# A change to a kernel

A Trainium2 kernel in raw Bass. Each change is traced through the code before it is run; then its result is given, and at the end why.

## The inputs

From the reference program:

~~~python
kernel_name = 'mk_xattn_ffn_d1_seqx_r8_78fb73'
~~~

The reference program's inputs, by name, type and shape:

~~~text
x: float32 [4, 256, 256]
itok_BxS_13_99985: int32 [4, 256]
ctx_2048: float32 [4, 256, 256]
L0_ffn_gate_w: float32 [1024, 256]
L0_ffn_gate_b: float32 [1024]
L0_ffn_val_w: float32 [1024, 256]
L0_ffn_val_b: float32 [1024]
L0_ffn_out_w: float32 [256, 1024]
L0_ffn_out_b: float32 [256]
~~~

## The kernel

This version passes the check below. Parts that the changes do not touch are left out, as marked.

~~~python
from contextlib import ExitStack
import numpy as np
import concourse.bass as bass
from concourse import mybir
ALU = mybir.AluOpType
ACT = mybir.ActivationFunctionType
AXIS_X = mybir.AxisListType.X
F32 = mybir.dt.float32
F32R = mybir.dt.float32r
BF16 = mybir.dt.bfloat16
I32 = mybir.dt.int32
P = 128
TOKENS, D = 1024, 256
E, F = 4, 256
HIDDEN = 4 * D
VOCAB = 12500
PER_EXPERT = VOCAB // E
TILES = TOKENS // P
GROUPS = 2
GT = TILES // GROUPS
GN = GT * P
KD = D // P
KH = HIDDEN // P
# ... lines 24 to 29 stand in the diff
CLIP = 1e-5
QMAX = 127.0
# ... lines 32 to 34 left out
def build(nc, x, ids, ctx_t, gate_t, val_t, out_t, gate_b, val_b, out_b, eye, out):
    with ExitStack() as stack:
        def sb(name, shape, dt):
            return stack.enter_context(nc.sbuf_tensor(name, shape, dt))
        def sem(name):
            return stack.enter_context(nc.semaphore(name))
        x_sb = sb("x_sb", [P, TILES, D], F32)
# ... lines 42 to 45 left out
        ctx_sb = sb("ctx_sb", [P, E, KD, F], F32)
        ctx_hi = sb("ctx_hi", [P, E, KD, F], F32R)
        ctx_lo = sb("ctx_lo", [P, E, KD, F], F32R)
        ge = sb("ge", [P, E - 1, TOKENS], BF16)
        mask = sb("mask", [P, E - 1, TOKENS], BF16)
        minus_half = sb("minus_half", [P, GT], F32)
        stats = sb("stats", [P, TILES, 6], F32)
        mean_var = sb("mean_var", [P, TILES, 2], F32)
        var_eps = sb("var_eps", [P, TILES], F32)
        rstd = sb("rstd", [P, TILES], F32)
        shift = sb("shift", [P, TILES], F32)
        shift2 = sb("shift2", [P, TILES], F32)
# ... lines 58 to 68 stand in the diff
        gamma = sb("gamma", [P, 3], F32)
        half = sb("half", [P, 3], F32)
        neg_half = sb("neg_half", [P, 3], F32)
# ... lines 72 to 82 stand in the diff
        x1b = sb("x1b", [P, TILES, D], F32)
        stats2 = sb("stats2", [P, TILES, 6], F32)
        mean_var2 = sb("mean_var2", [P, TILES, 2], F32)
        var_eps2 = sb("var_eps2", [P, TILES], F32)
# ... lines 87 to 95 left out
        qt = sb("qt", [P, TILES, KD + 1, P], BF16)
        gate_act = sb("gate_act", [P, 2, HIDDEN], F32)
        hid = sb("hid", [P, 2, HIDDEN], F32)
# ... lines 99 to 101 left out
        deq_out = sb("deq_out", [P, TILES], F32)
        hid_q = sb("hid_q", [P, 2, HIDDEN], BF16)
# ... lines 104 to 113 stand in the diff
        gamma_ps = [bank[7][:, i:i + 1] for i in range(3)]
        x_in = [sem(f"x_in{i}") for i in range(3)]
        ids_in = sem("ids_in")
        eye_in = sem("eye_in")
        ctx_in = [sem(f"ctx_in{e}") for e in range(E)]
        w_in = [sem(f"w_in{i}") for i in range(3)]
        bias_in = sem("bias_in")
# ... lines 121 to 126 left out
        shift_made = sem("shift_made")
        shift2_made = sem("shift2_made")
        deq_out_made = sem("deq_out_made")
        ln_chain = sem("ln_chain")
        var_ready = sem("var_ready")
        rstd_made = sem("rstd_made")
        h_made = sem("h_made")
        ht_done = sem("ht_done")
# ... lines 135 to 141 stand in the diff
        gu_made = sem("gu_made")
        gu_hi_made = sem("gu_hi_made")
        gu_lo_made = sem("gu_lo_made")
        y_done = sem("y_done")
        abs_summed = sem("abs_summed")
        w_total = sem("w_total")
        gamma_chain = sem("gamma_chain")
        gamma_made = sem("gamma_made")
        above_made = sem("above_made")
        w_q_made = sem("w_q_made")
        bias_chain = sem("bias_chain")
        bias_parts = sem("bias_parts")
        bias_placed = sem("bias_placed")
        x1_made = sem("x1_made")
        x1b_made = sem("x1b_made")
        var2_ready = sem("var2_ready")
# ... lines 158 to 172 left out
        hid_rounded = sem("hid_rounded")
        hid_q_made = sem("hid_q_made")
# ... lines 175 to 181 stand in the diff
        def in_group(g):
            return slice(g * GT, (g + 1) * GT)
        def flat(ap):
            return ap.rearrange("p a b -> p (a b)")
        block = stack.enter_context(nc.Block())
        @block.sync
        def _(sp):
            sp.dma_start(x_sb[:, 0:2, :], x_v[:, 0:2, :]).then_inc(x_in[0], 16)
            sp.dma_start(x_sb[:, 2:4, :], x_v[:, 2:4, :]).then_inc(x_in[1], 16)
# ... lines 191 to 214 stand in the diff
        def _(pool):
            pool.memset(minus_half[:, :], -0.5).then_inc(consts, 1)
            pool.memset(ones[:, :], 1.0).then_inc(consts, 1)
            pool.memset(bias_rows[:, :], 0.0).then_inc(consts, 1)
            def make_rstd(first, count, variance, result, ready, need, made):
                pool.wait_ge(ready, need)
# ... lines 221 to 231 stand in the diff
                pool.tensor_scalar(h2[:, j, :], h2[:, j, :], scale_x[:, j:j + 1], ROUND,
                                   ALU.mult, ALU.add).then_inc(h2_rounded, 1)
            def make_q(j):
                pool.wait_ge(h2_rounded, j + 1)
                pool.wait_ge(consts, 4)
                pool.tensor_scalar(q_ext[:, j, 0:D], h2[:, j, :], -ROUND, 1.0,
                                   ALU.add, ALU.mult).then_inc(q_made, 1)
            pool.wait_ge(consts, 1)
            make_rstd(0, 2, var_eps, rstd, var_ready, 1, rstd_made)
            make_rstd(2, 2, var_eps, rstd, var_ready, 2, rstd_made)
# ... lines 242 to 247 stand in the diff
                if e == 0:
                    pool.wait_ge(mask0_made, 1)
                elif e < E - 1:
# ... lines 251 to 270 stand in the diff
                pool.tensor_scalar(hid[:, j % 2, :], hid[:, j % 2, :], scale_h[:, j:j + 1], ROUND,
                                   ALU.mult, ALU.add).then_inc(hid_rounded, 1)
                pool.wait_ge(hid_rounded, j + 1)
                if j >= 2:
# ... lines 275 to 288 stand in the diff
            def split_ctx(e):
                act.wait_ge(ctx_in[e], 16)
                act.activation(ctx_hi[:, e, :, :], ctx_sb[:, e, :, :], ACT.Copy).then_inc(ctx_hi_made, 1)
            def split_ht(g, k):
                act.wait_ge(ht_done, KD * g + k + 1)
                act.activation(ht_hi[:, k, g * GN:(g + 1) * GN], ht_ps[k], ACT.Copy).then_inc(ht_hi_made, 1)
            def sum_weights(i, c):
                act.wait_ge(w_in[i], 16)
                if i + c:
                    act.wait_ge(abs_summed, 2 * i + c)
                act.activation(w_abs[:, :], w_sb[:, i, c * 1024:(c + 1) * 1024], ACT.Abs,
                               accum_out=w_sum[:, i, c:c + 1]).then_inc(abs_summed, 1)
            def norm(j, source, rs, sh, target, made):
                act.activation(target[:, j, :], source[:, j, :], ACT.Identity, scale=rs[:, j:j + 1],
                               bias=sh[:, j:j + 1]).then_inc(made, 1)
            def copy_qt(g, b):
                act.wait_ge(qt_done, 2 * g + b + 1)
                j = g * GT + 2 * b
                act.activation(qt[:, j:j + 2, :, :].rearrange("p j k t -> p (j k t)"),
                               flat(qt_ps[b]), ACT.Copy).then_inc(qt_made, 1)
            split_ctx(0)
            split_ctx(1)
            split_ht(0, 0)
            split_ht(0, 1)
# ... lines 313 to 350 stand in the diff
                        act.wait_ge(gv_done, CH * j + c + 1)
                        act.wait_ge(deq_made, j // GT + 1)
                        if j >= 2:
                            act.wait_ge(hid_made, CH * (j - 2) + c + 1)
                        act.activation(gate_act[:, j % 2, c * 512:(c + 1) * 512], gv_ps[2 * c], ACT.Silu,
                                       scale=deq[:, j, 0:1]).then_inc(gate_made, 1)
                    if c == 0 and j >= 2:
                        m = j - 2
                        act.wait_ge(hidt_done, m + 1)
# ... lines 360 to 368 stand in the diff
                        norm(t, x1, rstd2, shift2, h2, h2_made)
        @block.vector
        def _(dve):
            count = {"ln": 0}
# ... lines 373 to 379 stand in the diff
                before = count["ln"]
                for i, j in enumerate(tiles):
                    dve.wait_ge(ln_chain, before - len(tiles) + i + 1)
                    dve.bn_aggr(mv[:, j, :], st[:, j, :]).then_inc(ln_chain, 1)
                count["ln"] += len(tiles)
                dve.wait_ge(ln_chain, count["ln"])
                tiles = slice(tiles[0], tiles[-1] + 1)
                dve.tensor_scalar(ve[:, tiles], mv[:, tiles, 1], EPS, None, ALU.add).then_inc(ready, 1)
            def shift_of(g, mv, rs, sh, ready, need, made):
                dve.wait_ge(ready, need)
                tiles = in_group(g)
                dve.scalar_tensor_tensor(sh[:, tiles], mv[:, tiles, 0], -1.0, rs[:, tiles],
                                         ALU.mult, ALU.mult).then_inc(made, 1)
            def rest_ht(g, k):
                tokens = slice(g * GN, (g + 1) * GN)
                dve.wait_ge(ht_hi_made, KD * g + k + 1)
                dve.tensor_tensor(ht_lo[:, k, tokens], ht_ps[k], ht_hi[:, k, tokens].bitcast(F32),
                                  ALU.subtract).then_inc(ht_lo_made, 1)
# ... lines 398 to 404 stand in the diff
                                  ALU.is_ge).then_inc(ge_made, 1)
            def make_mask(e):
                dve.wait_ge(ge_made, e + 1)
                dve.tensor_tensor(mask[:, e, :], ge[:, e - 1, :], ge[:, e, :], ALU.subtract).then_inc(mask_made, 1)
            def make_gamma(i):
                dve.wait_ge(w_total, i + 1)
                dve.tensor_scalar(gamma[:, i:i + 1], gamma_ps[i], 1.0 / (HIDDEN * D), CLIP, ALU.mult,
                                  ALU.max).then_inc(gamma_chain, 1)
                dve.wait_ge(gamma_chain, i + 1)
                dve.tensor_scalar(half[:, i:i + 1], gamma[:, i:i + 1], 0.5, None, ALU.mult).then_inc(gamma_made, 1)
                dve.tensor_scalar(neg_half[:, i:i + 1], gamma[:, i:i + 1], -0.5, None, ALU.mult).then_inc(gamma_made, 1)
                dve.reciprocal(inv_gamma[:, i:i + 1], gamma[:, i:i + 1]).then_inc(gamma_made, 1)
            def find_above(i, c):
                dve.wait_ge(gamma_made, 3 * (i + 1))
                if i:
                    dve.wait_ge(w_q_made, 4 * i)
                part = slice(c * 1024, (c + 1) * 1024)
                dve.tensor_scalar(above[:, part], w_sb[:, i, part], half[:, i:i + 1], None,
                                  ALU.is_gt).then_inc(above_made, 1)
            def quantise(i, c):
                part = slice(c * 512, (c + 1) * 512)
                dve.wait_ge(above_made, 2 * i + c // 2 + 1)
                dve.scalar_tensor_tensor(w_q[:, i, part], w_sb[:, i, part], neg_half[:, i:i + 1], above[:, part],
# ... lines 428 to 451 stand in the diff
                dve.tensor_reduce(h2_max[:, tiles], h2[:, tiles, :], AXIS_X, ALU.max,
                                  apply_absolute_value=True).then_inc(scale_chain, 1)
            def scales_x(g):
                tiles = in_group(g)
                c = 7 * g + 2
                dve.wait_ge(scale_chain, c)
                dve.tensor_scalar(step_x[:, tiles], h2_max[:, tiles], CLIP, 1.0 / QMAX, ALU.max,
                                  ALU.mult).then_inc(scale_chain, 1)
                dve.wait_ge(scale_chain, c + 1)
                dve.reciprocal(scale_x[:, tiles], step_x[:, tiles]).then_inc(scale_x_made, 1)
                dve.wait_ge(consts, 4)
                dve.wait_ge(scale_x_made, g + 1)
                def spread(ap, n):
                    return ap[:, tiles].unsqueeze(2).to_broadcast([P, GT, n])
                dve.tensor_copy(q_ext[:, tiles, D:D + 3], spread(scale_x, 3)).then_inc(scale_chain, 1)
                dve.wait_ge(scale_chain, c + 2)
                dve.tensor_tensor(scale_r[:, tiles], scale_x[:, tiles], q_ext[:, tiles, D], ALU.subtract).then_inc(scale_chain, 1)
                dve.wait_ge(scale_chain, c + 3)
                dve.tensor_copy(q_ext[:, tiles, D + 3:D + 5], spread(scale_r, 2)).then_inc(scale_chain, 1)
                dve.wait_ge(scale_chain, c + 4)
                dve.tensor_tensor(scale_r2[:, tiles], scale_r[:, tiles], q_ext[:, tiles, D + 3], ALU.subtract).then_inc(scale_chain, 1)
                dve.wait_ge(scale_chain, c + 5)
                dve.tensor_copy(q_ext[:, tiles, D + 5], scale_r2[:, tiles]).then_inc(coef_made, 1)
                for i in range(2):
                    ins = dve.tensor_scalar(deq[:, tiles, i], step_x[:, tiles], gamma[:, i:i + 1], -1.0, ALU.mult, ALU.mult)
# ... lines 477 to 490 stand in the diff
                dve.wait_ge(x_in[i], 16)
                stats_of(tiles, x_sb, stats)
                variance_of(tiles, stats, mean_var, var_eps, var_ready)
            rest_ctx(0)
            for i, tiles in enumerate((first, second)):
                dve.wait_ge(rstd_made, i + 1)
                for j in tiles:
                    dve.tensor_scalar(h[:, j, :], x_sb[:, j, :], mean_var[:, j, 0:1], rstd[:, j:j + 1],
                                      ALU.subtract, ALU.mult).then_inc(h_made, 1)
# ... lines 500 to 580 stand in the diff
                    if j >= 2:
                        dve.wait_ge(hid_q_made, j - 1)
# ... lines 583 to 590 stand in the diff
                dve.wait_ge(hid_chain, 2 * j + 1)
                dve.tensor_scalar(step_h[:, j:j + 1], hid_max[:, j:j + 1], CLIP, 1.0 / QMAX, ALU.max,
                                  ALU.mult).then_inc(hid_chain, 1)
                dve.wait_ge(hid_chain, 2 * j + 2)
                dve.reciprocal(scale_h[:, j:j + 1], step_h[:, j:j + 1]).then_inc(scale_h_made, 1)
# ... lines 596 to 617 stand in the diff
                        if k == 0:
                            pe.wait_ge(h_made, g * GT + j + 1)
                        last = pe.transpose(ht_ps[k][:, j * P:(j + 1) * P],
                                            h[:, g * GT + j, k * P:(k + 1) * P], ident[:, :])
                    last.then_inc(ht_done, 1)
# ... lines 623 to 630 stand in the diff
                    for k in range(KD):
# ... lines 632 to 641 stand in the diff
                g, e, fb = unit(n)
                first, final = n % GU == 0, n % GU == GU - 1
# ... lines 644 to 658 stand in the diff
                for c in range(2):
                    last = pe.matmul(gamma_ps[i], ones[:, :], w_sum[:, i, c:c + 1], start=(c == 0), stop=(c == 1))
                last.then_inc(w_total, 1)
            def transpose_q(g, b):
                pe.wait_ge(q_made, g * GT + 2 * b + 2)
                pe.wait_ge(coef_made, g + 1)
                pe.wait_ge(ident_made, 1)
                pe.wait_ge(gamma_chain, 3)
                if g:
                    pe.wait_ge(qt_made, 2 * g)
                for j in range(2):
                    for k in range(KD + 1):
                        last = pe.transpose(qt_ps[b][:, j, k * P:(k + 1) * P],
                                            q_ext[:, g * GT + 2 * b + j, k * P:(k + 1) * P], ident_bf[:, :])
                last.then_inc(qt_done, 1)
# ... lines 674 to 685 stand in the diff
                for i in range(2):
                    for k in range(KD):
                        pe.matmul(gv_ps[2 * c + i], qt[:, j, k, :], gate_val[i][:, k, c * 512:(c + 1) * 512],
                                  start=(k == 0), stop=False)
                    last = pe.matmul(gv_ps[2 * c + i], qt[:, j, KD, :],
                                     bias_rows[:, i * HIDDEN + c * 512:i * HIDDEN + (c + 1) * 512],
                                     start=False, stop=True)
# ... lines 693 to 699 stand in the diff
                for k in range(KH):
                    last = pe.transpose(hidt_ps[j % 2][:, k, :], hid_q[:, j % 2, k * P:(k + 1) * P], ident_bf[:, :])
                last.then_inc(hidt_done, 1)
            def output(j):
                if j == 0:
# ... lines 705 to 736 stand in the diff
            for j in range(TILES):
                if j + 2 < TILES:
# ... lines 739 to 746 left out
def kernel(x, itok_BxS_13_99985, ctx_2048, L0_ffn_gate_w, L0_ffn_gate_b, L0_ffn_val_w, L0_ffn_val_b,
# ... lines 748 to 750 left out
    def lay(a):
        return np.ascontiguousarray(a)
    x, ids = np.asarray(x), np.asarray(itok_BxS_13_99985)
    ctx, gate, val, wo = (np.asarray(a) for a in (ctx_2048, L0_ffn_gate_w, L0_ffn_val_w, L0_ffn_out_w))
    arrays = {
        "x": lay(x.reshape(TOKENS, D)),
        "ids": lay(ids.reshape(P, TILES).T).reshape(TOKENS),
        "ctx_t": lay(ctx.transpose(0, 2, 1).reshape(E, KD, P, F).transpose(2, 0, 1, 3)),
# ... lines 759 to 766 stand in the diff
    nc = bacc.Bacc("TRN2", target_bir_lowering=False, num_devices=1)
    args = [nc.dram_tensor(name, a.shape, mybir.dt.from_np(a.dtype), kind="ExternalInput").ap()
            for name, a in arrays.items()]
    out = nc.dram_tensor("out", (TOKENS, D), F32, kind="ExternalOutput").ap()
    build(nc, *args, out)
    r = run_bass_kernel_spmd(nc, [arrays], core_ids=[0])
    return r.results[0]["out"].reshape(x.shape)
~~~

## The check

Each version is built for the chip and then run in the instruction-level simulator with its race detector on. The run must end, and the outputs must be finite and agree with the reference within bounds. A version can fail by a data race, a semaphore race, a deadlock, NaN or inf, wrong values, a read of memory that it has not written, or a refusal by the build. The simulator fills memory that was never written with NaN and refuses most reads of bytes that still belong to an earlier tile.

## Change 1, to the kernel above

~~~diff
--- before.py
+++ after.py
@@ -24,6 +24,9 @@
 FB = F // P
 UNITS = GROUPS * E * FB
 GU = E * FB
+RING = 4
+AHEAD = 3
+BC = 2 * HIDDEN // P
 QCOLS = D + P
 CH = HIDDEN // 512
 EPS = 1e-5
@@ -58,11 +61,9 @@
         h = sb("h", [P, TILES, D], F32)
         ht_hi = sb("ht_hi", [P, KD, TOKENS], F32R)
         ht_lo = sb("ht_lo", [P, KD, TOKENS], F32R)
-        silu = sb("silu", [P, 2, GN], F32)
-        silu_masked = sb("silu_masked", [P, 2, GN], F32)
-        gu = sb("gu", [P, 2, GN], F32)
-        gu_hi = sb("gu_hi", [P, 2, GN], F32R)
-        gu_lo = sb("gu_lo", [P, 2, GN], F32R)
+        gu = sb("gu", [P, RING, GN], F32)
+        gu_hi = sb("gu_hi", [P, RING, GN], F32R)
+        gu_lo = sb("gu_lo", [P, RING, GN], F32R)
         w_sb = sb("w_sb", [P, 3, 2048], F32)
         w_abs = sb("w_abs", [P, 1024], BF16)
         w_sum = sb("w_sum", [P, 3, 2], F32)
@@ -72,11 +73,11 @@
         inv_gamma = sb("inv_gamma", [P, 3], F32)
         above = sb("above", [P, 2048], BF16)
         w_q = sb("w_q", [P, 3, 2048], BF16)
-        bias_sb = sb("bias_sb", [P, 2, KH], F32)
-        bias_n = sb("bias_n", [P, 2, KH], F32)
-        bias_r = sb("bias_r", [P, 2, KH], F32)
-        bias_r2 = sb("bias_r2", [P, 2, KH], F32)
-        bias_part = sb("bias_part", [P, 3, 2, KH], BF16)
+        bias_sb = sb("bias_sb", [P, BC], F32)
+        bias_n = sb("bias_n", [P, BC], F32)
+        bias_r = sb("bias_r", [P, BC], F32)
+        bias_r2 = sb("bias_r2", [P, BC], F32)
+        bias_part = sb("bias_part", [P, 3, BC], BF16)
         bias_rows = sb("bias_rows", [P, 2 * HIDDEN], BF16)
         out_b_sb = sb("out_b_sb", [P, D], F32)
         x1 = sb("x1", [P, TILES, D], F32)
@@ -104,10 +105,10 @@
         hid_t = sb("hid_t", [P, 2, KH, P], BF16)
         result = sb("result", [P, TILES, D], F32)
         bank = [stack.enter_context(nc.psum_tensor(f"bank{i}", [P, 512], F32)) for i in range(8)]
-        y_ps = [bank[i][:, 0:D] for i in range(GT)]
-        gv_ps = [bank[i][:, :] for i in (4, 5, 0, 1)]
-        p_ps = [bank[4][:, :], bank[5][:, :]]
-        hidt_ps = [bank[2 + i][:, :].bitcast(BF16).rearrange("p (k t) -> p k t", k=KH) for i in range(2)]
+        y_ps = [bank[j // 2][:, j % 2 * D:(j % 2 + 1) * D] for j in range(GT)]
+        p_ps = [bank[2 + i][:, :] for i in range(RING)]
+        gv_ps = [bank[2 + i][:, :] for i in range(4)]
+        hidt_ps = [bank[i][:, :].bitcast(BF16).rearrange("p (k t) -> p k t", k=KH) for i in range(2)]
         ht_ps = [bank[6][:, :], bank[7][:, :]]
         qt_ps = [bank[6 + i][:, 0:QCOLS].bitcast(BF16).rearrange("p (j c) -> p j c", j=2) for i in range(2)]
         o_ps = [bank[6][:, 0:D], bank[7][:, 0:D]]
@@ -135,7 +136,7 @@
         ht_hi_made = sem("ht_hi_made")
         ht_lo_made = sem("ht_lo_made")
         ctx_hi_made = sem("ctx_hi_made")
-        ctx_lo_made = sem("ctx_lo_made")
+        ctx_lo_made = [sem(f"ctx_lo_made{e}") for e in range(E)]
         p_done = sem("p_done")
         silu_made = sem("silu_made")
         silu_masked_made = sem("silu_masked_made")
@@ -175,7 +176,9 @@
         hidt_done = sem("hidt_done")
         hidt_made = sem("hidt_made")
         o_done = sem("o_done")
+        scaled_made = sem("scaled_made")
         result_made = sem("result_made")
+        last_result_made = sem("last_result_made")
         stored = sem("stored")
         x_v = x.rearrange("(p j) d -> p j d", p=P)
         out_v = out.rearrange("(p j) d -> p j d", p=P)
@@ -191,24 +194,23 @@
             sp.dma_start(ident[:, :], eye).then_inc(eye_in, 16)
             sp.dma_start(ctx_sb[:, 0, :, :], ctx_t[:, 0, :, :]).then_inc(ctx_in[0], 16)
             sp.dma_start(ids_sb[:, :], ids.partition_broadcast(P)).then_inc(ids_in, 16)
+            sp.dma_start(x_sb[:, in_group(1), :], x_v[:, in_group(1), :]).then_inc(x_in[2], 16)
             for e in range(1, E):
                 sp.dma_start(ctx_sb[:, e, :, :], ctx_t[:, e, :, :]).then_inc(ctx_in[e], 16)
-            sp.dma_start(x_sb[:, in_group(1), :], x_v[:, in_group(1), :]).then_inc(x_in[2], 16)
             for i, w in enumerate((gate_t, val_t, out_t)):
                 sp.dma_start(w_sb[:, i, :], w).then_inc(w_in[i], 16)
-            sp.dma_start(bias_sb[:, 0, :], gate_b).then_inc(bias_in, 16)
-            sp.dma_start(bias_sb[:, 1, :], val_b).then_inc(bias_in, 16)
+            sp.dma_start(bias_sb[0:P // 2, :], gate_b).then_inc(bias_in, 16)
+            sp.dma_start(bias_sb[P // 2:P, :], val_b).then_inc(bias_in, 16)
             sp.dma_start(out_b_sb[:, :], out_b.partition_broadcast(P)).then_inc(out_b_in, 16)
             sp.wait_ge(bias_parts, 3)
             sp.wait_ge(consts, 3)
             for row, part in enumerate((0, 1, 2, 0, 1, 0)):
-                for i in range(2):
-                    sp.dma_start(
-                        bias_rows[row:row + 1, i * HIDDEN:(i + 1) * HIDDEN],
-                        bias_part[:, part, i, :],
-                    ).then_inc(bias_placed, 16)
+                sp.dma_start(bias_rows[row:row + 1, :], bias_part[:, part, :]).then_inc(bias_placed, 16)
             for j in range(TILES):
-                sp.wait_ge(result_made, j + 1)
+                if j < TILES - 1:
+                    sp.wait_ge(result_made, j + 1)
+                else:
+                    sp.wait_ge(last_result_made, 1)
                 sp.dma_start(out_v[:, j, :], result[:, j, :]).then_inc(stored, 16)
             sp.wait_ge(stored, 16 * TILES)
         @block.gpsimd
@@ -221,11 +223,18 @@
                 tiles = slice(first, first + count)
                 pool.tensor_tensor(result[:, tiles], variance[:, tiles], minus_half[:, 0:count],
                                    ALU.pow).then_inc(made, 1)
-            def make_x1b(g):
+            def make_x1b(j):
                 pool.wait_ge(out_b_in, 16)
-                for j in range(g * GT, (g + 1) * GT):
-                    pool.wait_ge(x1_made, j + 1)
-                    pool.tensor_tensor(x1b[:, j, :], x1[:, j, :], out_b_sb[:, :], ALU.add).then_inc(x1b_made, 1)
+                pool.wait_ge(x1_made, j // 2 + 1)
+                pool.tensor_tensor(x1b[:, j, :], x1[:, j, :], out_b_sb[:, :], ALU.add).then_inc(x1b_made, 1)
+            def rest_ctx(e):
+                pool.wait_ge(ctx_hi_made, e + 1)
+                pool.tensor_tensor(ctx_lo[:, e, :, :], ctx_sb[:, e, :, :], ctx_hi[:, e, :, :].bitcast(F32),
+                                   ALU.subtract).then_inc(ctx_lo_made[e], 1)
+            def add_result(j):
+                pool.wait_ge(scaled_made, j + 1)
+                pool.wait_ge(x1b_made, j + 1)
+                pool.tensor_tensor(result[:, j, :], result[:, j, :], x1b[:, j, :], ALU.add).then_inc(result_made, 1)
             def round_h2(j):
                 pool.wait_ge(scale_x_made, j // GT + 1)
                 pool.wait_ge(h2_made, j + 1)
@@ -242,6 +251,8 @@
             pool.memset(q_ext[:, :, D:QCOLS], 0.0).then_inc(consts, 1)
             pool.wait_ge(ge_made, 1)
             pool.tensor_scalar(mask[:, 0, :], ge[:, 0, :], -1.0, 1.0, ALU.mult, ALU.add).then_inc(mask0_made, 1)
+            rest_ctx(1)
+            make_rstd(GT, GT, var_eps, rstd, var_ready, 3, rstd_made)
             for n in range(UNITS):
                 g, e, fb = unit(n)
                 pool.wait_ge(silu_made, n + 1)
@@ -251,20 +262,20 @@
                     pool.wait_ge(mask_made, e)
                 else:
                     pool.wait_ge(ge_made, E - 1)
-                if n >= 2:
-                    pool.wait_ge(gu_made, n - 1)
                 tokens = slice(g * GN, (g + 1) * GN)
                 chosen = mask[:, e, tokens] if e < E - 1 else ge[:, E - 2, tokens]
-                pool.tensor_tensor(silu_masked[:, n % 2, :], silu[:, n % 2, :], chosen,
+                pool.tensor_tensor(gu[:, n % RING, :], gu[:, n % RING, :], chosen,
                                    ALU.mult).then_inc(silu_masked_made, 1)
-                if n == 2:
-                    make_rstd(GT, GT, var_eps, rstd, var_ready, 3, rstd_made)
-                if n == 10:
+                if n in (0, 2):
+                    rest_ctx(n // 2 + 2)
+                if n == 11:
                     make_rstd(0, GT, var_eps2, rstd2, var2_ready, 1, rstd2_made)
-                if n in (13, 14):
-                    for j in range(2 * (n - 13), 2 * (n - 12)):
-                        round_h2(j)
-                        make_q(j)
+                if n in (12, 13):
+                    make_x1b(2 * (n - 12))
+                    make_x1b(2 * (n - 12) + 1)
+            for j in range(GT):
+                round_h2(j)
+                make_q(j)
             make_rstd(GT, GT, var_eps2, rstd2, var2_ready, 2, rstd2_made)
             for j in range(TILES):
                 pool.wait_ge(scale_h_made, j + 1)
@@ -275,14 +286,16 @@
                     pool.wait_ge(hidt_done, j - 1)
                 pool.tensor_scalar(hid_q[:, j % 2, :], hid[:, j % 2, :], -ROUND, 1.0,
                                    ALU.add, ALU.mult).then_inc(hid_q_made, 1)
-                if j == 0:
-                    make_x1b(0)
                 if j == 1:
                     for t in range(GT, TILES):
                         round_h2(t)
                         make_q(t)
-                if j == 2:
-                    make_x1b(1)
+                if j in (2, 3, 4, 5):
+                    make_x1b(j + 2)
+                if j >= 3:
+                    add_result(j - 3)
+            for j in range(TILES - 3, TILES - 1):
+                add_result(j)
         @block.scalar
         def _(act):
             nc.scalar.preload_act_table(ACT.Silu)
@@ -313,38 +326,45 @@
             for n in range(UNITS + 1):
                 if n < UNITS:
                     act.wait_ge(p_done, n + 1)
-                    if n >= 2:
-                        act.wait_ge(silu_masked_made, n - 1)
-                    act.activation(silu[:, n % 2, :], p_ps[n % 2], ACT.Silu).then_inc(silu_made, 1)
+                    if n >= RING:
+                        act.wait_ge(gu_lo_made, n - RING + 1)
+                    act.activation(gu[:, n % RING, :], p_ps[n % RING], ACT.Silu).then_inc(silu_made, 1)
                 if n >= 1:
                     m = n - 1
                     act.wait_ge(gu_made, m + 1)
-                    if m >= 2:
-                        act.wait_ge(y_done, m - 1)
-                    act.activation(gu_hi[:, m % 2, :], gu[:, m % 2, :], ACT.Copy).then_inc(gu_hi_made, 1)
+                    if m >= RING:
+                        act.wait_ge(y_done, m - RING + 1)
+                    act.activation(gu_hi[:, m % RING, :], gu[:, m % RING, :], ACT.Copy).then_inc(gu_hi_made, 1)
                 if n == 0:
                     split_ctx(2)
                     split_ctx(3)
                 if n in (1, 2):
-                    sum_weights(0, n - 1)
-                if n in (3, 4):
                     act.wait_ge(shift_made, 1)
-                    for j in range(GT + 2 * (n - 3), GT + 2 * (n - 2)):
+                    for j in range(GT + 2 * (n - 1), GT + 2 * n):
                         norm(j, x_sb, rstd, shift, h, h_made)
+                if n == 3:
+                    sum_weights(0, 0)
+                    sum_weights(0, 1)
                 if n == 5:
+                    sum_weights(1, 0)
+                if n == 4:
                     split_ht(1, 0)
                     split_ht(1, 1)
-                if n in (6, 7):
-                    sum_weights(1, n - 6)
+                if n == 6:
+                    sum_weights(1, 1)
                 if n in (8, 9):
                     sum_weights(2, n - 8)
-                if n in (11, 12):
+                if n in (12, 13):
                     act.wait_ge(shift2_made, 1)
-                    for j in range(2 * (n - 11), 2 * (n - 10)):
+                    for j in range(2 * (n - 12), 2 * (n - 11)):
                         norm(j, x1, rstd2, shift2, h2, h2_made)
-                if n == 16:
-                    copy_qt(0, 0)
-                    copy_qt(0, 1)
+            copy_qt(0, 0)
+            copy_qt(0, 1)
+            def scale_output(j):
+                act.wait_ge(o_done, j + 1)
+                act.wait_ge(deq_out_made, j + 1)
+                act.activation(result[:, j, :], o_ps[j % 2], ACT.Copy,
+                               scale=deq_out[:, j:j + 1]).then_inc(scaled_made, 1)
             for j in range(TILES + 2):
                 for c in range(CH):
                     if j < TILES:
@@ -360,9 +380,11 @@
                         if m >= 2:
                             act.wait_ge(o_done, m - 1)
                         act.activation(hid_t[:, m % 2, :, :], hidt_ps[m % 2], ACT.Copy).then_inc(hidt_made, 1)
-                    if c == 0 and j == 2:
-                        copy_qt(1, 0)
-                        copy_qt(1, 1)
+                        if j == 2:
+                            copy_qt(1, 0)
+                            copy_qt(1, 1)
+                        if j >= 3:
+                            scale_output(j - 3)
                 if j == 0:
                     act.wait_ge(shift2_made, 2)
                     for t in range(GT, TILES):
@@ -373,7 +395,7 @@
             def stats_of(tiles, source, st, ready=None):
                 for j in tiles:
                     if ready is not None:
-                        dve.wait_ge(ready, j + 1)
+                        dve.wait_ge(ready, j // 2 + 1)
                     dve.bn_stats(st[:, j, :], source[:, j, :]).then_inc(ln_chain, 1)
                     count["ln"] += 1
             def variance_of(tiles, st, mv, ve, ready):
@@ -398,7 +420,7 @@
             def rest_ctx(e):
                 dve.wait_ge(ctx_hi_made, e + 1)
                 dve.tensor_tensor(flat(ctx_lo[:, e, :, :]), flat(ctx_sb[:, e, :, :]),
-                                  flat(ctx_hi[:, e, :, :]).bitcast(F32), ALU.subtract).then_inc(ctx_lo_made, 1)
+                                  flat(ctx_hi[:, e, :, :]).bitcast(F32), ALU.subtract).then_inc(ctx_lo_made[e], 1)
             def make_ge(i):
                 dve.wait_ge(ids_in, 16)
                 dve.tensor_scalar(ge[:, i, :], ids_sb[:, :], float((i + 1) * PER_EXPERT), None,
@@ -428,24 +450,27 @@
                                          ALU.is_lt, ALU.subtract).then_inc(w_q_made, 1)
             def split_bias():
                 dve.wait_ge(bias_in, 32)
+                dve.wait_ge(gamma_made, 6)
                 for i in range(2):
-                    dve.tensor_scalar(bias_n[:, i, :], bias_sb[:, i, :], inv_gamma[:, i:i + 1], -1.0,
+                    rows = slice(i * P // 2, (i + 1) * P // 2)
+                    dve.tensor_scalar(bias_n[rows, :], bias_sb[rows, :], inv_gamma[rows, i:i + 1], -1.0,
                                       ALU.mult, ALU.mult).then_inc(bias_chain, 1)
                 dve.wait_ge(bias_chain, 2)
-                dve.tensor_copy(bias_part[:, 0, :, :], bias_n[:, :, :]).then_inc(bias_parts, 1)
+                dve.tensor_copy(bias_part[:, 0, :], bias_n[:, :]).then_inc(bias_parts, 1)
                 dve.wait_ge(bias_parts, 1)
-                dve.tensor_tensor(bias_r[:, :, :], bias_n[:, :, :], bias_part[:, 0, :, :], ALU.subtract).then_inc(bias_chain, 1)
+                dve.tensor_tensor(bias_r[:, :], bias_n[:, :], bias_part[:, 0, :], ALU.subtract).then_inc(bias_chain, 1)
                 dve.wait_ge(bias_chain, 3)
-                dve.tensor_copy(bias_part[:, 1, :, :], bias_r[:, :, :]).then_inc(bias_parts, 1)
+                dve.tensor_copy(bias_part[:, 1, :], bias_r[:, :]).then_inc(bias_parts, 1)
                 dve.wait_ge(bias_parts, 2)
-                dve.tensor_tensor(bias_r2[:, :, :], bias_r[:, :, :], bias_part[:, 1, :, :], ALU.subtract).then_inc(bias_chain, 1)
+                dve.tensor_tensor(bias_r2[:, :], bias_r[:, :], bias_part[:, 1, :], ALU.subtract).then_inc(bias_chain, 1)
                 dve.wait_ge(bias_chain, 4)
-                dve.tensor_copy(bias_part[:, 2, :, :], bias_r2[:, :, :]).then_inc(bias_parts, 1)
+                dve.tensor_copy(bias_part[:, 2, :], bias_r2[:, :]).then_inc(bias_parts, 1)
             def add_y(g):
                 dve.wait_ge(y_done, GU * (g + 1))
-                for j in range(GT):
-                    t = g * GT + j
-                    dve.tensor_tensor(x1[:, t, :], x_sb[:, t, :], y_ps[j], ALU.add).then_inc(x1_made, 1)
+                for b in range(2):
+                    tiles = slice(g * GT + 2 * b, g * GT + 2 * b + 2)
+                    dve.tensor_tensor(flat(x1[:, tiles, :]), flat(x_sb[:, tiles, :]), bank[b][:, :],
+                                      ALU.add).then_inc(x1_made, 1)
             def find_max(g, half_of):
                 tiles = slice(g * GT + 2 * half_of, g * GT + 2 * half_of + 2)
                 dve.wait_ge(h2_made, tiles.stop)
@@ -477,14 +502,12 @@
                 ins.then_inc(deq_made, 1)
             def gu_unit(n):
                 dve.wait_ge(silu_masked_made, n + 1)
-                if n >= 2:
-                    dve.wait_ge(gu_lo_made, n - 1)
-                dve.tensor_tensor(gu[:, n % 2, :], silu_masked[:, n % 2, :], p_ps[n % 2], ALU.mult).then_inc(gu_made, 1)
+                dve.tensor_tensor(gu[:, n % RING, :], gu[:, n % RING, :], p_ps[n % RING], ALU.mult).then_inc(gu_made, 1)
             def lo_unit(n):
                 dve.wait_ge(gu_hi_made, n + 1)
-                if n >= 2:
-                    dve.wait_ge(y_done, n - 1)
-                dve.tensor_tensor(gu_lo[:, n % 2, :], gu[:, n % 2, :], gu_hi[:, n % 2, :].bitcast(F32),
+                if n >= RING:
+                    dve.wait_ge(y_done, n - RING + 1)
+                dve.tensor_tensor(gu_lo[:, n % RING, :], gu[:, n % RING, :], gu_hi[:, n % RING, :].bitcast(F32),
                                   ALU.subtract).then_inc(gu_lo_made, 1)
             first, second = [0, 1], [2, 3]
             for i, tiles in enumerate((first, second)):
@@ -500,81 +523,76 @@
             make_ge(0)
             rest_ht(0, 0)
             rest_ht(0, 1)
-            rest_ctx(1)
             dve.wait_ge(eye_in, 16)
             dve.tensor_copy(ident_bf[:, :], ident[:, :]).then_inc(ident_made, 1)
+            dve.wait_ge(x_in[2], 16)
+            stats_of([4, 5, 6, 7], x_sb, stats)
+            variance_of([4, 5, 6, 7], stats, mean_var, var_eps, var_ready)
             between = {
                 0: lambda: make_ge(1),
-                1: lambda: rest_ctx(2),
-                2: lambda: stats_of([6, 7], x_sb, stats),
-                3: lambda: make_ge(2),
-                4: lambda: find_above(0, 0),
-                5: lambda: quantise(0, 0),
-                6: lambda: rest_ht(1, 1),
-                7: lambda: quantise(0, 2),
-                8: lambda: find_above(1, 0),
-                9: lambda: stats_of(first, x1, stats2, x1_made),
-                10: lambda: variance_of([0, 1, 2, 3], stats2, mean_var2, var_eps2, var2_ready),
-                11: lambda: quantise(1, 1),
-                12: lambda: quantise(1, 3),
+                1: lambda: make_ge(2),
+                5: lambda: rest_ht(1, 1),
+                6: lambda: find_above(0, 1),
+                7: lambda: quantise(0, 1),
+                8: lambda: quantise(0, 3),
+                9: lambda: find_above(1, 1),
+                10: lambda: stats_of(first, x1, stats2, x1_made),
+                11: lambda: quantise(1, 0),
+                12: lambda: quantise(1, 2),
                 13: lambda: find_max(0, 1),
+                14: lambda: find_above(2, 0),
+                15: lambda: quantise(2, 0),
             }
             def behind(n):
                 if n == 0:
                     make_mask(1)
+                    shift_of(1, mean_var, rstd, shift, rstd_made, 3, shift_made)
                 if n == 1:
-                    dve.wait_ge(x_in[2], 16)
-                    stats_of([4, 5], x_sb, stats)
-                if n == 2:
-                    variance_of([4, 5, 6, 7], stats, mean_var, var_eps, var_ready)
-                    rest_ctx(3)
-                if n == 3:
                     make_mask(2)
+                if n == 4:
+                    rest_ht(1, 0)
+                if n == 5:
                     make_gamma(0)
-                if n == 4:
-                    find_above(0, 1)
-                if n == 5:
-                    rest_ht(1, 0)
+                    find_above(0, 0)
                 if n == 6:
-                    quantise(0, 1)
+                    quantise(0, 0)
                 if n == 7:
-                    quantise(0, 3)
+                    quantise(0, 2)
+                if n == 8:
                     make_gamma(1)
-                if n == 8:
+                    find_above(1, 0)
+                if n == 9:
                     add_y(0)
-                if n == 9:
+                if n == 10:
                     stats_of(second, x1, stats2, x1_made)
+                    variance_of([0, 1, 2, 3], stats2, mean_var2, var_eps2, var2_ready)
+                if n == 11:
                     split_bias()
-                if n == 10:
-                    find_above(1, 1)
-                    quantise(1, 0)
+                    quantise(1, 1)
                     shift_of(0, mean_var2, rstd2, shift2, rstd2_made, 1, shift2_made)
-                if n == 11:
-                    quantise(1, 2)
                 if n == 12:
                     find_max(0, 0)
                     make_gamma(2)
                 if n == 13:
                     scales_x(0)
+                    quantise(1, 3)
                 if n == 14:
-                    find_above(2, 0)
                     find_above(2, 1)
+                if n == 15:
+                    quantise(2, 1)
             for n in range(UNITS):
                 gu_unit(n)
-                if n == 3:
-                    shift_of(1, mean_var, rstd, shift, rstd_made, 3, shift_made)
                 if n in between:
                     between[n]()
                 lo_unit(n)
                 behind(n)
+            quantise(2, 2)
             add_y(1)
-            stats_of([4, 5, 6, 7], x1, stats2, x1_made)
-            variance_of([4, 5, 6, 7], stats2, mean_var2, var_eps2, var2_ready)
             def finish(j):
                 dve.wait_ge(o_done, j + 1)
                 dve.wait_ge(x1b_made, j + 1)
                 dve.scalar_tensor_tensor(result[:, j, :], o_ps[j % 2], deq_out[:, j:j + 1], x1b[:, j, :],
-                                         ALU.mult, ALU.add).then_inc(result_made, 1)
+                                         ALU.mult, ALU.add).then_inc(last_result_made, 1)
             for j in range(TILES):
                 for c in range(CH):
                     dve.wait_ge(gate_made, CH * j + c + 1)
@@ -583,8 +601,6 @@
                     part = slice(c * 512, (c + 1) * 512)
                     dve.scalar_tensor_tensor(hid[:, j % 2, part], gv_ps[2 * c + 1], deq[:, j, 1:2],
                                              gate_act[:, j % 2, part], ALU.mult, ALU.mult).then_inc(hid_made, 1)
-                    if c == 0 and j >= 3:
-                        finish(j - 3)
                 dve.wait_ge(hid_made, CH * (j + 1))
                 dve.tensor_reduce(hid_max[:, j:j + 1], hid[:, j % 2, :], AXIS_X, ALU.max,
                                   apply_absolute_value=True).then_inc(hid_chain, 1)
@@ -596,22 +612,21 @@
                 dve.tensor_scalar(deq_out[:, j:j + 1], step_h[:, j:j + 1], gamma[:, 2:3], -1.0, ALU.mult,
                                   ALU.mult).then_inc(deq_out_made, 1)
                 if j == 0:
+                    stats_of([4, 5, 6, 7], x1, stats2, x1_made)
+                    variance_of([4, 5, 6, 7], stats2, mean_var2, var_eps2, var2_ready)
+                    quantise(2, 3)
                     shift_of(1, mean_var2, rstd2, shift2, rstd2_made, 2, shift2_made)
-                    for c in range(4):
-                        quantise(2, c)
                 if j == 1:
                     find_max(1, 0)
                     find_max(1, 1)
                     scales_x(1)
             dve.wait_ge(deq_out_made, TILES)
-            for j in range(TILES - 3, TILES):
-                finish(j)
+            finish(TILES - 1)
         @block.tensor
         def _(pe):
             def transpose_h(g):
                 if g:
                     pe.wait_ge(ht_lo_made, KD * g)
-                    pe.wait_ge(gamma_chain, 1)
                 pe.wait_ge(eye_in, 16)
                 for k in range(KD):
                     for j in range(GT):
@@ -623,8 +638,8 @@
             def product(n):
                 g, e, fb = unit(n)
                 tokens = slice(g * GN, (g + 1) * GN)
-                if n >= 2:
-                    pe.wait_ge(gu_made, n - 1)
+                if n >= RING:
+                    pe.wait_ge(gu_made, n - RING + 1)
                 pe.wait_ge(ctx_hi_made, e + 1)
                 terms = ((ctx_hi, ht_hi), (ctx_lo, ht_hi), (ctx_hi, ht_lo))
                 for i, (w, moving) in enumerate(terms):
@@ -632,10 +647,10 @@
                         if i == 0:
                             pe.wait_ge(ht_hi_made, KD * g + k + 1)
                         if i == 1:
-                            pe.wait_ge(ctx_lo_made, e + 1)
+                            pe.wait_ge(ctx_lo_made[e], 1)
                         if i == 2:
                             pe.wait_ge(ht_lo_made, KD * g + k + 1)
-                        last = pe.matmul(p_ps[n % 2], w[:, e, k, fb * P:(fb + 1) * P], moving[:, k, tokens],
+                        last = pe.matmul(p_ps[n % RING], w[:, e, k, fb * P:(fb + 1) * P], moving[:, k, tokens],
                                          start=(i + k == 0), stop=(i == 2 and k == KD - 1))
                 last.then_inc(p_done, 1)
             def project(n):
@@ -644,15 +659,18 @@
                 pe.wait_ge(gu_lo_made, n + 1)
                 for j in range(GT):
                     if first and g:
-                        pe.wait_ge(x1_made, j + 1)
+                        pe.wait_ge(x1_made, j // 2 + 1)
                     tokens = slice(j * P, (j + 1) * P)
-                    pe.matmul(y_ps[j], gu_hi[:, n % 2, tokens], ctx_hi[:, e, fb, :], start=first, stop=False)
-                    pe.matmul(y_ps[j], gu_hi[:, n % 2, tokens], ctx_lo[:, e, fb, :], start=False, stop=False)
-                    last = pe.matmul(y_ps[j], gu_lo[:, n % 2, tokens], ctx_hi[:, e, fb, :], start=False, stop=final)
+                    pe.matmul(y_ps[j], gu_hi[:, n % RING, tokens], ctx_hi[:, e, fb, :],
+                              start=first and j % 2 == 0, stop=False, skip_group_check=True)
+                    pe.matmul(y_ps[j], gu_hi[:, n % RING, tokens], ctx_lo[:, e, fb, :],
+                              start=False, stop=False, skip_group_check=True)
+                    last = pe.matmul(y_ps[j], gu_lo[:, n % RING, tokens], ctx_hi[:, e, fb, :],
+                                     start=False, stop=final and j % 2 == 1, skip_group_check=True)
                 last.then_inc(y_done, 1)
             def total_weights(i):
                 pe.wait_ge(abs_summed, 2 * (i + 1))
-                pe.wait_ge(ht_lo_made, KD * GROUPS if i else KD)
+                pe.wait_ge(ht_lo_made, KD * GROUPS)
                 if i == 2:
                     pe.wait_ge(gamma_chain, 2)
                 pe.wait_ge(consts, 2)
@@ -674,12 +692,10 @@
             gate_val = [w_q[:, i, :].rearrange("p (k n) -> p k n", k=KD) for i in range(2)]
             w_out = w_q[:, 2, :].rearrange("p (k n) -> p k n", k=KH)
             def gate_value(j, c):
-                if j == 0 and c == 0:
-                    pe.wait_ge(gu_made, UNITS)
+                if j == 0:
+                    pe.wait_ge(gu_made, UNITS - 2 + 2 * c)
                     pe.wait_ge(w_q_made, 8)
-                    pe.wait_ge(bias_placed, 16 * 12)
-                elif j == 0:
-                    pe.wait_ge(x1_made, GT + 2)
+                    pe.wait_ge(bias_placed, 16 * 6)
                 else:
                     pe.wait_ge(hid_made, CH * (j - 1) + c + 1)
                 pe.wait_ge(qt_made, j // 2 + 1)
@@ -693,7 +709,7 @@
                 last.then_inc(gv_done, 1)
             def transpose_hidden(j):
                 if j < 2:
-                    pe.wait_ge(x1_made, TILES)
+                    pe.wait_ge(x1_made, TILES // 2)
                 else:
                     pe.wait_ge(hidt_made, j - 1)
                 pe.wait_ge(hid_q_made, j + 1)
@@ -705,32 +721,31 @@
                     pe.wait_ge(w_q_made, 12)
                     pe.wait_ge(qt_made, 2 * GROUPS)
                 if j >= 2:
-                    pe.wait_ge(result_made, j - 1)
+                    pe.wait_ge(scaled_made, j - 1)
                 pe.wait_ge(hidt_made, j + 1)
                 for k in range(KH):
                     last = pe.matmul(o_ps[j % 2], hid_t[:, j % 2, k, :], w_out[:, k, :],
                                      start=(k == 0), stop=(k == KH - 1))
                 last.then_inc(o_done, 1)
             transpose_h(0)
-            product(0)
-            product(1)
-            for n in range(UNITS - 1):
-                if n + 2 < UNITS:
-                    product(n + 2)
+            for n in range(AHEAD):
+                product(n)
+            for n in range(UNITS):
+                if n + AHEAD < UNITS:
+                    product(n + AHEAD)
                 project(n)
-                if n == 2:
+                if n == 1:
+                    transpose_h(1)
+                if n == 3:
                     total_weights(0)
-                if n == 3:
-                    transpose_h(1)
                 if n == 6:
                     total_weights(1)
                 if n == 9:
                     total_weights(2)
-                if n == 13:
+                if n == 14:
                     transpose_q(0, 0)
                     transpose_q(0, 1)
             gate_value(0, 0)
-            project(UNITS - 1)
             gate_value(0, 1)
             gate_value(1, 0)
             gate_value(1, 1)
@@ -759,8 +774,8 @@
         "gate_t": lay(gate.T.reshape(KD, P, HIDDEN).transpose(1, 0, 2)).reshape(P, KD * HIDDEN),
         "val_t": lay(val.T.reshape(KD, P, HIDDEN).transpose(1, 0, 2)).reshape(P, KD * HIDDEN),
         "out_t": lay(wo.T.reshape(KH, P, D).transpose(1, 0, 2)).reshape(P, KH * D),
-        "gate_b": lay(np.asarray(L0_ffn_gate_b).reshape(P, KH)),
-        "val_b": lay(np.asarray(L0_ffn_val_b).reshape(P, KH)),
+        "gate_b": lay(np.asarray(L0_ffn_gate_b).reshape(P // 2, BC)),
+        "val_b": lay(np.asarray(L0_ffn_val_b).reshape(P // 2, BC)),
         "out_b": lay(np.asarray(L0_ffn_out_b)),
         "eye": np.eye(P, dtype=np.float32),
     }
~~~

### Trace

1. The hunks in order.
 - Constants RING=4, AHEAD=3 and BC=16 appear.
 - `silu` and `silu_masked` go; `gu`, `gu_hi`, `gu_lo` get four slots.
 - Bias tiles become [128, 16].
 - `y_ps` is packed two per bank in banks 0-1; `p_ps` and `gv_ps` take banks 2-5; `hidt_ps` takes banks 0-1.
 - `ctx_lo_made` becomes a list; `scaled_made` and `last_result_made` are new.
 - SP: x group 1 loads earlier, six bias row DMAs, a separate last store wait.
 - Pool: per-tile `make_x1b`, `rest_ctx`, `add_result`, in-place masking, a new rstd position.
 - ACT: ring waits, reordered side work, `scale_output`.
 - DVE: wide `add_y`, ring units, new `between`/`behind` tables, one `finish`.
 - PE: three products ahead, changed start flags, changed bank waits.
 - Host: biases reshaped (64, 16).

2. Ring `gu`. Who protects slot 0 when ACT writes unit 4? ACT waits `gu_lo_made >= 1`. `lo_unit(0)` is the last reader and itself waited for `gu_hi_made`, so the ACT copy is finished too. Pool multiplies in place after `silu_made`, and DVE multiplies in place after `silu_masked_made`. `gu_hi` and `gu_lo` slot 0 for unit 4 wait `y_done >= 1`; for unit 15 they wait 12, project(11). Each user of slot m%4 is covered.

3. PSUM ring. product(4) rewrites bank 2 after `gu_made >= 1`; product(15) waits 12, unit 11, the same bank 5. The Silu read precedes that increment through the mask chain. gate_value(0,0) writes banks 2-3, last used by units 12 and 13, and waits `UNITS - 2 = 14`. gate_value(0,1) writes banks 4-5 and waits 16. Both counts match.

4. Packed `y_ps`. Does a flag destroy a partial sum? Tile j=0 starts, clearing the has_written bits of the whole 2 KiB bank as the Trainium skill's "PSUM — Partial Sum Buffer" states. Its other two matmuls accumulate. Tile j=1 has start=False, finds clear bits and overwrites, then accumulates. Columns 0-255 and 256-511 are disjoint. Unit 1 has start=False everywhere and adds. At unit 8 bank 0 restarts after `x1_made >= 1` and bank 1 after 2, and `add_y(0)` increments once per bank. The data flow is right.

5. Bank 7. `transpose_h(1)` lost its `gamma_chain` wait, but it now precedes total_weights(0), which waits `ht_lo_made >= 4`. Can total_weights(1) write bank 7 while `make_gamma(0)` reads it? No direct wait remains for i=1. PE reaches it after project(6), which waited `gu_lo_made >= 7`; DVE issues `lo_unit(6)` after `behind(5)`, where `make_gamma(0)` waits on its own `gamma_chain >= 1`. The read is complete by that chain. i=2 waits 2 explicitly, and transpose_q waits 3.

6. Start-up liveness. PE issues products 0-2, then product(3), project(0), product(4), project(1), `transpose_h(1)`. product(4) needs ctx_lo for e=2, made by Pool after its unit 0 from ACT's n=0 splits. `transpose_h(1)` needs `h_made` 8: ACT norms at n=1,2 need `shift_made` 1, issued in `behind(0)` after `rstd_made` 3, which Pool produced before its loop from `var_ready` 3. ACT copies `gu_hi(0)` before that wait, so DVE can reach `behind(0)`. No cycle.

7. Middle. total_weights(0) after project(3) needs `ht_lo_made` 4. DVE issues these in `behind(4)` and `between[5]`. `gu_unit(5)` needs product(5), and `lo_unit(5)` needs ACT n=6, hence product(6), issued before project(3). ACT supplies `abs_summed` 2 at n=3. `make_gamma(0)` then proceeds. product(8), issued before project(5), finds ht parts 3-4 on their way. `add_y(0)` at `behind(9)` needs `y_done` 8; units up to 9 need only products already issued.

8. Quantising order. `above` fills (0,0),(0,1); quantise 0-3 follow at 6, 7, 7, 8. `find_above(1,0)` then waits `w_q_made` 4. Pieces (1,0)..(1,3) finish at `behind(13)`, before `find_above(2,0)` in `between[14]`. Pieces (2,0)..(2,3) end in j=0, giving 12 for output(0). The counts match their part indices.

9. Second LayerNorm. Stats pairs at 10 are contiguous in `ln_chain`, then variance; Pool's rstd2 after unit 11; shift in `behind(11)`; norms at ACT n=12,13; `find_max` at `behind(12)` and `between[13]` wait `h2_made` 2 and 4. Pool rounds only after its loop, while PE waits `q_made` after project(14). Pool's unit 15 needs product(15), issued before project(12), so this resolves. For tiles 4-7 `j // 2 + 1` gives 3, 3, 4, 4, matching two increments of `add_y(1)`.

10. Bias. Rows 0-63 hold gate, 64-127 val. Flattening p*16+c gives 1024 gate values then 1024 val values, matching `i * HIDDEN`. Both inputs of the second tensor_scalar start at partition 64. Six DMAs give 96 = 16*6. The earlier version already flattened 128 partitions into one row.

11. Output tail. ACT at j=3..9 issues `scale_output` 0..6; Pool adds 0..4 in the loop, then 5, 6; DVE finishes 7 with its own semaphore. SP waits 1..7 and then `last_result_made`. output(7) waits `scaled_made` 6, covering output(5) in bank 7. ACT at j=9 copies hid_t(7) before waiting for `o_done` 7. The PE loop lines are left out, but the old DVE `finish(j - 3)` stood before hid(j,1) just as the new wait stands before gate_act(j,1), so the required output order is unchanged. `make_x1b` runs 0-3 at units 12-13, then 4-7 at j=2..5: x1b counts precede each use.

12. Banks 0-1 for `hidt_ps` wait `x1_made` 4, both reads of `add_y(1)`. Banks 6-7 for output(0) wait `qt_made` 4.

13. Operands and space. Pool's new work touches only SBUF. ACT reads PSUM with a [P,1] scale. `gu` tiles grow from 20 to 24 KiB. The printed and implied old tiles sum to about 202 KiB, and that version builds. With the new `gu` tiles it is about 206 KiB, which lies below 208 KiB.

14. Sharing of semaphores. ctx_lo comes from two engines but has one semaphore per e. `h_made` gets DVE's four before ACT's four, because ACT's norms follow products that needed the first four.

15. No fault is established. The riskiest access is total_weights(1) on bank 7, closed by `pe.wait_ge(gu_lo_made, n + 1)` in project(6). The remaining doubt is the check's view of the packed groups and of space. A pass is forecast.

Verdict before the run: it passes the check (chance of passing: 82 in 100).

### Result

The version passed the check.

## Why change 1 passed

A near version failed with a semaphore race:

~~~text
SemaphoreRace: DVE (I-952) increments semaphore 174:result_made from 7 to 8 and is not ordered after SP (I-84)'s wait for it >= 5, which can be met by Pool (I-289) (incremented it to 5) and also by this update: on hardware the wait may pass after either.
~~~

From that version to this one:

~~~diff
--- before.py
+++ after.py
@@ -179,4 +179,5 @@
         scaled_made = sem("scaled_made")
         result_made = sem("result_made")
+        last_result_made = sem("last_result_made")
         stored = sem("stored")
         x_v = x.rearrange("(p j) d -> p j d", p=P)
@@ -207,5 +208,8 @@
                 sp.dma_start(bias_rows[row:row + 1, :], bias_part[:, part, :]).then_inc(bias_placed, 16)
             for j in range(TILES):
-                sp.wait_ge(result_made, j + 1)
+                if j < TILES - 1:
+                    sp.wait_ge(result_made, j + 1)
+                else:
+                    sp.wait_ge(last_result_made, 1)
                 sp.dma_start(out_v[:, j, :], result[:, j, :]).then_inc(stored, 16)
             sp.wait_ge(stored, 16 * TILES)
@@ -589,5 +593,5 @@
                 dve.wait_ge(x1b_made, j + 1)
                 dve.scalar_tensor_tensor(result[:, j, :], o_ps[j % 2], deq_out[:, j:j + 1], x1b[:, j, :],
-                                         ALU.mult, ALU.add).then_inc(result_made, 1)
+                                         ALU.mult, ALU.add).then_inc(last_result_made, 1)
             for j in range(TILES):
                 for c in range(CH):
~~~

The easiest break was in the output tail, where two engines finish the tiles of `result`, after ACT's `scale_output` has written tiles 0 to 6. Pool's `add_result` finishes tiles 0 to 6 and counts `result_made`. DVE's `finish(TILES - 1)` writes tile 7 after waiting only for `o_done`, `x1b_made` and `deq_out_made`. None of these waits covers Pool's last additions. `add_result(4)` is issued after the last `hid_q` write, the very write that starts the chain to output(7) and DVE.

The near version let DVE increment `result_made` too. The message reports that SP's wait for at least 5 could be met by Pool's increment or by DVE's. If DVE's counted early, SP would store tile 4 before Pool had added `x1b`; this data effect was not run.

Here DVE ends with `.then_inc(last_result_made, 1)` and SP takes tile 7 through `sp.wait_ge(last_result_made, 1)`. `result_made` then has one producer, in tile order, with values 1 to 7. The rule comes from the message: a wait must not be satisfiable by another engine's unordered increment in place of the one it counts.

On a chip. No chip run of this version is shown, and a pass in the simulator leaves that open.

The trace in hindsight. The forecast was right. Step 11 decided it: "DVE finishes 7 with its own semaphore", and SP waits 1 to 7, then the new semaphore. It did not say why the split is needed, and step 14, on shared semaphores, left `result_made` out. Step 15 ranked bank 7 as riskiest; its chain through `gu_lo_made` 7 recounts correctly. Step 11 inferred the order of the PE output loop, whose lines are left out, from the place of the old `finish(j - 3)`. The old total of about 202 KiB in step 13 also rests partly on tiles not printed. The pass settles, for the builder and simulator, the doubts about packed groups and space.

To carry over. When the last of a series of results moves to another engine than the rest, check whether its increment of the shared semaphore is ordered after the other engine's increments or after the waits that count them. If it is ordered after neither, an earlier tile's wait can be met by the wrong increment.
